# A change to a kernel

A Trainium2 kernel in raw Bass. Each change is traced through the code before it is run; then its result is given, and at the end why.

## The inputs

The reference program's inputs, by name, type and shape:

~~~text
x: float32 [4, 512, 128]
cond_1024: float32 [4, 128]
ctx_1024: float32 [4, 77, 128]
L0_xcond_attn1_wq: float32 [128, 1024]
L0_xcond_attn1_wk: float32 [128, 1024]
L0_xcond_attn1_wv: float32 [128, 1024]
L0_xcond_attn1_wo: float32 [1024, 128]
L0_xcond_attn1_bo: float32 [128]
L0_xcond_attn2_wq: float32 [128, 1024]
L0_xcond_attn2_wk: float32 [128, 1024]
L0_xcond_attn2_wv: float32 [128, 1024]
L0_xcond_attn2_wo: float32 [1024, 128]
L0_xcond_attn2_bo: float32 [128]
L0_xcond_ff_w1: float32 [128, 1024]
L0_xcond_ff_b1: float32 [1024]
L0_xcond_ff_w2: float32 [512, 128]
L0_xcond_ff_b2: float32 [128]
L0_xcond_norm1_w: float32 [128, 256]
L0_xcond_norm1_b: float32 [256]
L0_xcond_norm2_w: float32 [128, 256]
L0_xcond_norm2_b: float32 [256]
L0_xcond_norm3_w: float32 [128, 256]
L0_xcond_norm3_b: float32 [256]
L0_ffn_ln_g: float32 [128]
L0_ffn_ln_b: float32 [128]
L0_ffn_Wq: float32 [128, 1024]
L0_ffn_Wk: float32 [128, 1024]
L0_ffn_Wv: float32 [128, 1024]
L0_ffn_q_scale: float32 [16, 1, 64]
L0_ffn_k_scale: float32 [16, 1, 64]
L0_ffn_Wo: float32 [1024, 128]
L0_ffn_gate_w: float32 [128, 8]
L0_ffn_gate_b: float32 [8]
L0_ffn_w1: float32 [8, 128, 512]
L0_ffn_b1: float32 [8, 512]
L0_ffn_w2: float32 [8, 512, 128]
L0_ffn_b2: float32 [8, 128]
L1_xcond_W: float32 [128, 128]
L1_xcond_kernel: float32 [256, 384]
L1_xcond_recurrent_kernel: float32 [128, 384]
L1_xcond_bias: float32 [384]
L1_ffn_gate_w: float32 [8, 128]
L1_ffn_w1: float32 [8, 128, 512]
L1_ffn_w2: float32 [8, 512, 128]
~~~

## The kernel

This version passes the check below. Parts that the changes do not touch are left out, as marked.

~~~python
import math
from contextlib import ExitStack
import concourse.bass as bass
from concourse import mybir
F32 = mybir.dt.float32
BF16 = mybir.dt.bfloat16
U32 = mybir.dt.uint32
ALU = mybir.AluOpType
ACT = mybir.ActivationFunctionType
AX = mybir.AxisListType
P = 128
B = 4
S = 512
NT = S // P
CTX = 77
CPAD = 96
NP = 8
HD = 64
E = 8
FC = 4
# ... lines 21 to 28 left out
LATE = {"masks": 2 * P, "ones_half": P, "cond_t": B, "norm_w": 6 * P, "norm_b": 6, "ctx_t": B * CPAD, "ctx_k": 3 * P,
        "bo1_rows": P, "bo2_rows": P, "ffb2_rows": P, "ln_cols": 2, "g_rows": P, "b_rows": P, "qk_gain": 2 * NP,
# ... lines 31 to 35 left out
def layer_norm(nc, ln, name, src, eps_sb, ident, rows_out=None, cols_out=None, scale=None, shift=None,
               add_to=None, gain_rows=None, bias_rows=None, per=NT):
    n_tiles = B * per
    with ExitStack() as ctx:
# ... lines 40 to 42 left out
        std, rstd = sb("std", [P, n_tiles]), sb("rstd", [P, n_tiles])
        xn = rows_out if gain_rows is None and rows_out is not None else sb("xn", [P, n_tiles, P])
# ... lines 45 to 49 left out
        def _(dve):
# ... lines 51 to 56 left out
            last.then_inc(ln["aggr"].sem, 1)
            wait(dve, "sqrt", 1)
            dve.reciprocal(rstd[:], std[:]).then_inc(ln["rstd"].sem, 1)
            wait(dve, "rstd", 1)
            for b in range(B):
                for i in range(b * per, (b + 1) * per):
                    last = dve.tensor_scalar(xn[:, i, :], src[:, i // per * NT + i % per, :], mv[:, i, 0:1], rstd[:, i:i + 1], ALU.subtract,
                                             ALU.mult)
                last.then_inc(ln["xn"].sem, 1)
            if gain_rows is not None:
                wait(dve, "xn", B)
                dve.tensor_tensor(xn[:], xn[:], gain_rows, ALU.mult).then_inc(ln["gained"].sem, 1)
                wait(dve, "gained", 1)
                dve.tensor_tensor(xn[:], xn[:], bias_rows, ALU.add).then_inc(ln["biased"].sem, 1)
                wait(dve, "biased", 1)
                dve.tensor_tensor(rows_out[:], xn[:], add_to[:], ALU.add)
        @block.scalar
        def _(act):
            wait(act, "aggr", 1)
            act.activation(std[:], mv[:, :, 1], ACT.Sqrt, bias=eps_sb).then_inc(ln["sqrt"].sem, 1)
            if cols_out is not None:
                for b in range(B):
                    wait(act, "turned", b + 1)
                    act.activation(cols_out(b), tp[b][:, 0:per * P], ACT.Identity, bias=shift(b), scale=scale(b))
        if cols_out is not None:
            @block.tensor
            def _(pe):
                for b in range(B):
                    wait(pe, "xn", b + 1)
                    for j in range(per):
                        last = pe.transpose(tp[b][:, j * P:(j + 1) * P], xn[:, b * per + j, :], ident)
                    last.then_inc(ln["turned"].sem, 1)
    for what, n in (("stats", 1), ("aggr", 1), ("sqrt", 1), ("rstd", 1), ("xn", B), ("turned", B * (cols_out is not None)),
                    ("gained", gain_rows is not None), ("biased", gain_rows is not None)):
# ... lines 91 to 97 left out
def turns(eng, turn):
    for pair in range(NP):
        turn(pair)
def attention(nc, spent, name, h_cols, y, wqkv, wo, ident, out_bias=None, masks=None, norm=None, q_scale=1.0, on_pool=None):
    causal = masks is not None
    U = 2 * NT
# ... lines 104 to 111 left out
    with ExitStack() as ctx:
# ... lines 113 to 142 left out
        def _(sp):
            def turn(pair):
# ... lines 145 to 148 left out
            turns(sp, turn)
        @block.tensor
        def _(pe):
# ... lines 152 to 213 left out
            def turn(pair):
                for b in range(B):
                    it = pair * B + b
                    first = isinstance(pair, int) and it == 0
# ... lines 218 to 220 left out
                    if first:
# ... lines 222 to 224 left out
                    if norm is not None:
                        project_v(it, b)
                        if not first:
# ... lines 228 to 230 left out
                    if norm is None:
                        project_v(it, b)
                        if not first:
# ... lines 234 to 248 left out
            turns(pe, turn)
            project_out(NP * B - 1, NP - 1)
        @block.scalar
        def _(act):
# ... lines 253 to 283 left out
            def turn(pair):
# ... lines 285 to 317 left out
            turns(act, turn)
        @block.vector
        def _(dve):
# ... lines 321 to 340 left out
            def turn(pair):
                for b in range(B):
                    it = pair * B + b
                    first = isinstance(pair, int) and it == 0
# ... lines 345 to 351 left out
                    if not first:
# ... lines 353 to 376 left out
            turns(dve, turn)
            add_out(NP * B - 1, B - 1)
def first_causal(nc, spent, name, h_cols, y, wqkv, wo, ident, masks, norm, q_scale, kc, vc):
    U = 2 * B
# ... lines 381 to 667 left out
def context_attention(nc, spent, name, h_cols, y, keys, outs, s_outs, ident, out_bias):
# ... lines 669 to 672 left out
    with ExitStack() as ctx:
# ... lines 674 to 683 left out
        s_sc, s_top, s_shift, s_exp, s_total, s_rt, s_pn, s_pt, s_pte, s_po, s_y, s_y0, s_pad = (
            sem(n) for n in ("sc", "top", "shift", "exp", "total", "rt", "pn", "pt", "pte", "po", "y", "y0", "pad"))
# ... lines 686 to 695 left out
        def _(pe):
            def scores(i):
                for half in range(2):
                    u = 2 * i + half
                    wait_positive(pe, s_shift, u - 1)
# ... lines 701 to 732 left out
        def _(act):
            act.preload_act_table_set("natural_log_exp_and_others")
            for i in range(NTT + 2):
                if i < NTT:
                    for u in (2 * i, 2 * i + 1):
                        act.wait_ge(s_shift, u + 1)
# ... lines 739 to 756 left out
        def _(dve):
# ... lines 758 to 760 left out
            def shift(u):
# ... lines 762 to 764 left out
                dve.tensor_tensor(banks(shifted[:, u % 2, :]), scored(u), by_head, ALU.subtract).then_inc(s_shift, 1)
# ... lines 766 to 778 left out
            for u in range(2 * NTT + 2):
# ... lines 780 to 783 left out
                if u < 2 * NTT:
                    shift(u)
# ... lines 786 to 856 left out
def first_experts(nc, spent, name, h_cols, acc, gates, w1, b1, w2):
    RING = 3
    with ExitStack() as ctx:
# ... lines 860 to 868 left out
        s_up, s_gelu, s_down, s_acc = sem("up"), sem("gelu"), sem("down"), sem("acc")
# ... lines 870 to 879 left out
        def _(pe):
# ... lines 881 to 886 left out
            def second_product(e):
                wait_positive(pe, s_acc, e - 1)
# ... lines 889 to 908 left out
        def _(dve):
            for e in range(E):
                dve.wait_ge(s_down, e + 1)
                wait_positive(dve, s_acc, e)
# ... lines 913 to 916 left out
                last.then_inc(s_acc, 1)
def best_experts(nc, name, h_cols, h_rows, acc, gw, ident, numbers, scratch, w1, w2):
    NTT, UNITS, RING = B * NT, E * B, 8
    with ExitStack() as ctx:
# ... lines 921 to 936 left out
        first, turned, up, down = pb("first"), pb("turned"), pb("up"), pb("down")
        sums = [pb(f"sums{b}") for b in range(B)]
        s_w, s_fetch = [sem(f"w{k}") for k in range(2)], [sem(f"fetch{k}") for k in range(RING)]
        (s_copy, s_fill, s_numbers, s_lg, s_step, s_exp, s_tiles, s_tp, s_best, s_places, s_float, s_lists, s_slots, s_turn, s_tokens, s_up, s_gelu,
         s_down, s_result, s_spread, s_sums) = (
            sem(n) for n in ("copy", "fill", "numbers", "lg", "step", "exp", "tiles", "tp", "best", "places", "float", "lists", "slots", "turn", "tokens",
# ... lines 943 to 953 left out
        def _(pool):
            pool.wait_ge(s_copy, 16)
            pool.wait_ge(s_slots, B)
            for i, e, b in units:
                wait_positive(pool, s_turn, i - RING + 1)
# ... lines 959 to 962 left out
        def _(pe):
# ... lines 964 to 966 left out
            def turn_tokens(i, e, b):
                pe.wait_ge(s_fetch[i % RING], 16 * (i // RING + 1))
                wait_positive(pe, s_tokens, i - 1)
                pe.transpose(turned[:, i % 2 * P:i % 2 * P + P], fetched[:, i % RING, :], ident).then_inc(s_turn, 1)
# ... lines 971 to 991 left out
            for i in range(NTT):
                last = pe.matmul(first[:, i * E:(i + 1) * E], h_cols[:, i * P:(i + 1) * P], gw, start=True, stop=True)
# ... lines 994 to 1025 left out
        def _(dve):
            def spread_of(x):
                return x[:].rearrange("p (t a) -> p t a", a=1).broadcast_to([P, NTT, E])
            def take_tokens(i, e, b):
                dve.wait_ge(s_turn, i + 1)
# ... lines 1031 to 1045 left out
            dve.tensor_copy(logits[:], first[:, 0:NTT * E].rearrange("p (t e) -> p t e", e=E)).then_inc(s_step, 1)
# ... lines 1047 to 1174 left out
def recurrence(nc, x_t, score_w, gate_w, h_w, x_w, mask_l, mask_r, spread, h0_t, later):
    with ExitStack() as ctx:
# ... lines 1177 to 1184 left out
        def late_sem(n):
            return ctx.enter_context(nc.semaphore(f"bg_{n}"))
# ... lines 1187 to 1193 left out
        fill = sb("fill", 2 * P, BF16)
        ps_sg, ps_own, ps_tz = pb("ps_sg"), pb("ps_own"), pb("ps_tz")
        ps_s, ps_g, ps_t, ps_z = ps_sg[:, 0:P], ps_sg[:, P:2 * P], ps_tz[:, 0:P], ps_tz[:, P:2 * P]
        (s_init, s_load, s_table, s_score, s_ownmm, s_total, s_rcmm, s_zmm, s_max, s_exp, s_pt, s_rt, s_own, s_prer, s_thr, s_prez,
         s_thz, s_u, s_cin, s_cand, s_tz, s_onez, s_tc, s_h, s_olds, s_hist) = (
            sem(n) for n in ("init", "load", "table", "score", "ownmm", "total", "rcmm", "zmm", "max", "exp", "pt", "rt", "own",
                             "prer", "thr", "prez", "thz", "u", "cin", "cand", "tz", "onez", "tc", "h", "olds", "hist"))
        h_cols, x, y, g_rows, b_rows, gain, bias, ident = (later[n] for n in (
            "h_cols", "x", "y", "g_rows", "b_rows", "gain", "bias", "ident"))
        w1, b1, w2, wqkv, wo, kc, vc, masks, qk_gain, gw, gb_rows, b2 = (later[n] for n in (
            "w1", "b1", "w2", "wqkv", "wo", "kc", "vc", "masks", "qk_gain", "gate_w", "gate_b_rows", "b2"))
        bk_in, bk_pair, bk_turn, bk_out = pb("bg_in"), [pb("bg_pair0"), pb("bg_pair1")], pb("bg_turn"), pb("bg_out")
        RING = 3
        w1_sb, w2_sb, b1_sb = tile("w1", RING, FC * P), tile("w2", RING, FC, P), tile("b1", E, FC)
        u, sq, hid = tile("u", 3, S), tile("sq", 2, S), tile("hid", 2, S)
        half_gates = tile("half_gates", B * NT * E)
        s_w = [late_sem(f"w{i}") for i in range(RING)]
        s_b1, s_up, s_bu, s_bsq, s_poly, s_arg, s_bth, s_hid, s_down, s_acc = (
            late_sem(n) for n in ("b1", "up", "u", "sq", "poly", "arg", "th", "hid", "down", "acc"))
        xn = tile("xn", B, P)
        stats, mv, var, rstd, nshift, power = (tile(n, *k) for n, k in (
            ("stats", (B, 6)), ("mv", (B, 2)), ("var", (B,)), ("rstd", (B,)), ("shift", (B,)), ("power", (B,))))
# ... lines 1216 to 1223 stand in the diff
        qk_sq, ss, rn, rows = tile("qk_sq", 4, HD), tile("ss", 4), tile("rn", 4), tile("rows", 2 * P)
        q_sb, k_own, v_own = tile("q", P), tile("k_own", P), tile("v_own", 3, P)
        probs, o_sb = tile("probs", 2, S), tile("o", P)
        amax, asum, arsum, q_gain10, inverse = tile("amax", 2), tile("asum", 2), tile("arsum", 2), tile("q_gain10", NP), tile("inverse", 1)
        s_wa = [late_sem(f"wa{i}") for i in range(2)]
        (s_pj, s_asq, s_ss, s_av, s_rn, s_rows, s_qkt, s_aq, s_asc, s_amax, s_aexp, s_art, s_apn, s_apt, s_apte, s_val, s_oe, s_awo, s_add) = (
            late_sem(n) for n in ("pj", "asq", "ss", "av", "rn", "rows", "qkt", "aq", "asc", "amax", "aexp", "art", "apn", "apt", "apte",
                                  "val", "oe", "awo", "add"))
        block = ctx.enter_context(nc.Block())
        n_init = 16
        history = x_t
        C, U = E * FC, NP * B
        PACE = {1: 2, 2: 2, 3: 3}
# ... lines 1237 to 1251 stand in the diff
            return states[:, at + 2:at + 3 * B:3]
        def own_tiles(of, g):
            return of[:].rearrange("p (b t) d -> p b t d", t=NT)[:, :, g, :]
        def source(norm):
            return own_tiles(x if norm[1] == "i" else y, norm[0])
        def turned_probs(g, m):
            return u[:, 0:2, :] if PACE[g] == 2 and m % 2 else hid[:]
        def qk_bank(g):
            return bk_out if PACE[g] == 2 else bk_turn
        def chunks_at(t, first):
            for g, at in EXPERTS.items():
                if 0 <= t - at - first < C:
                    yield g, t - at - first, (g - 1) * C + t - at - first
        def units_at(t, stage):
            for g, at in ATTENTION.items():
                n, rest = divmod(t - at - STAGES[PACE[g]][stage], PACE[g])
                if rest == 0 and 0 <= n < U:
                    yield g, n, (g - 1) * U + n
        def norms_at(t, first):
            for at, norm in enumerate(NORMS):
                if t == FIRST[norm] + first:
                    yield at, norm
        def gating_at(t, first):
            for at, g in enumerate(GATING):
                if t == GATING[g] + first:
                    yield at, g
        def experts_at(t, first):
            for g, at in EXPERTS.items():
                e, rest = divmod(t - at - first, FC)
                if rest == 0 and 0 <= e < E:
                    yield g, e, (g - 1) * E + e
# ... lines 1283 to 1301 left out
        def _(pe):
# ... lines 1303 to 1312 left out
            def up(g, n, m):
                e, f = m // FC, n % FC
                wait_positive(pe, s_bu, m)
                if n == 0:
                    pe.wait_ge(s_rows, g * U)
                    pe.wait_ge(s_av, g * U)
                    pe.wait_ge(s_cols, g)
# ... lines 1320 to 1322 left out
            def down(g, n, m, half):
                e, f = m // FC, n % FC
                pe.wait_ge(s_hid, m + 1)
                if f == 0:
                    wait_positive(pe, s_acc, (e - 1) * B)
# ... lines 1328 to 1334 left out
            def project(g, n, m):
# ... lines 1336 to 1339 left out
                wait_positive(pe, s_bu, (g - 1) * C)
# ... lines 1341 to 1343 left out
            def turn_qk(g, n, m):
                pe.wait_ge(s_rows, m + 1)
                if PACE[g] == 2:
                    wait_positive(pe, s_add, m - 3)
                else:
                    wait_positive(pe, s_apte, 2 * (m - 2) + 2)
                    wait_positive(pe, s_xt, turned)
                wait_positive(pe, s_hid, (g - 1) * C)
# ... lines 1352 to 1354 left out
            def scores(g, n, m):
# ... lines 1356 to 1359 left out
                wait_positive(pe, s_acc, (g - 1) * E * B)
# ... lines 1361 to 1370 left out
            def turn_probs(g, n, m, j):
# ... lines 1372 to 1374 left out
                wait_positive(pe, s_xt, turned)
                if PACE[g] == 3 and j == 0:
# ... lines 1377 to 1381 left out
            def values(g, n, m):
# ... lines 1383 to 1386 left out
                if PACE[g] == 2:
# ... lines 1388 to 1395 left out
            def project_out(g, n, m):
                pe.wait_ge(s_oe, m + 1)
                pe.matmul(bk_out[:, P:2 * P], o_sb[:], wo_sb[:, m // B % 2, :], start=True, stop=True).then_inc(s_awo, 1)
            def turn_rows(at, norm):
                nonlocal turned
                pe.wait_ge(s_norm, B * at + B)
                pe.wait_ge(s_apte, taken)
                pe.wait_ge(s_aq, (taken + 1) // 2)
                if norm[1] == "i":
                    pe.wait_ge(s_hid, norm[0] * C)
                    turned += 1
                for j in range(B):
                    last = pe.transpose(bk_turn[:, j * P:(j + 1) * P], xn[:, j, :], ident)
                last.then_inc(s_turn, 1)
            def gate_logits(at, g):
                pe.wait_ge(s_cols, g)
                pe.wait_ge(s_aexp, 2 * g * U)
                for j in range(B):
                    last = pe.matmul(bk_pair[1][:, j * E:(j + 1) * E], tokens[:, j, g * P:(g + 1) * P], gw, start=True, stop=True)
                last.then_inc(s_lg, 1)
            def turn_gates(at, g):
                pe.wait_ge(s_gate, at + 1)
# ... lines 1418 to 1426 stand in the diff
                busy = False
                for g, n, m in chunks_at(t, 4):
                    down(g, n, m, 1)
                    busy = True
                for g, n, m in units_at(t, "turn"):
                    turn_qk(g, n, m)
                    busy = True
                for j in range(2):
# ... lines 1435 to 1440 stand in the diff
            def before_scores(t):
                busy = False
                for g, n, m in chunks_at(t, 0):
                    up(g, n, m)
                    busy = True
                for g, n, m in chunks_at(t, 3):
                    down(g, n, m, 0)
                    busy = True
                for g, n, m in units_at(t, "project"):
                    project(g, n, m)
                    busy = True
                for g, n, m in units_at(t, "out"):
                    project_out(g, n, m)
                    busy = True
                for g, n, m in units_at(t, "scores"):
                    scores(g, n, m)
                    busy = True
                for g, n, m in units_at(t, "values"):
                    values(g, n, m)
                    busy = True
                for at, norm in norms_at(t, 4):
                    if norm[1] != "h":
                        turn_rows(at, norm)
                        busy = True
                for at, g in gating_at(t, 5):
# ... lines 1466 to 1475 stand in the diff
            for t in range(S):
                if t:
                    pe.wait_ge(s_own, t)
                wait_positive(pe, s_xt, t // P)
                for c in range(4):
                    pe.matmul(ps_own[32 * c:32 * c + B, 0:96], x_t[:, B * t:B * (t + 1)], x_w[:, c, :], start=True, stop=False,
                              tile_position=(0, 32 * c), skip_group_check=True)
                busy = t and before_scores(t - 1)
                wait_positive(pe, s_u, t)
                pe.matmul(ps_s[:, 0:CTX + 1], mask_l, mask_r[:, 0:CTX + 1], start=True, stop=False, skip_group_check=True)
                if not busy:
                    wait_positive(pe, s_prez, t)
                    for i in range(6):
                        fill_in(2 * P, ps_tz)
                pe.wait_ge(s_h, t + 1)
                for b in range(B):
                    last = pe.matmul(ps_s[32 * b:32 * b + B, 0:CTX + 1], state(t), score_w[:, b, 0:CTX + 1], start=False, stop=True,
                                     tile_position=(0, 32 * b), skip_group_check=True)
                last.then_inc(s_score, 1)
                for c in range(4):
                    last = pe.matmul(ps_own[32 * c:32 * c + B, 0:P], state(t), h_w[:, c, :], start=False, stop=True,
                                     tile_position=(0, 32 * c), skip_group_check=True)
# ... lines 1498 to 1510 left out
        def _(act):
# ... lines 1512 to 1522 left out
                act.wait_ge(s_arg, m + 1)
                wait_positive(act, s_hid, m - 1)
                if n < 2:
                    act.wait_ge(s_add, g * U)
                act.activation((bk_turn, bk_out)[m % 2][:], sq[:, m % 2, :], ACT.Tanh).then_inc(s_bth, 1)
            def normalise(at, norm, j):
                act.wait_ge(s_rstd, 4 * at + 4)
                act.activation(xn[:, j, :], source(norm)[:, j, :], ACT.Identity, bias=nshift[:, j:j + 1],
                               scale=rstd[:, j:j + 1]).then_inc(s_norm, 1)
            def take_rows(at, norm):
                g, which = norm
                act.wait_ge(s_turn, 1 + sum(w != "h" for _, w in NORMS[:at]))
                if which == "g":
                    act.activation(tokens[:, :, g * P:(g + 1) * P], bk_turn[:].rearrange("p (b t) -> p b t", t=P), ACT.Identity,
                                   bias=bias, scale=gain).then_inc(s_cols, 1)
                else:
                    act.activation(x_t[:].rearrange("p (t b) -> p b t", b=B)[:, :, g * P:(g + 1) * P],
                                   bk_turn[:].rearrange("p (b t) -> p b t", t=P), ACT.Copy).then_inc(s_xt, 1)
            def gate_exponentials(at, g):
                act.wait_ge(s_gstep, 6 * at + 3)
                act.activation(expd[:], shifted[:], ACT.Exp).then_inc(s_gexp, 1)
            def take_gates(at, g):
# ... lines 1545 to 1551 stand in the diff
                wait_positive(act, s_ss, m)
                act.activation(qk_sq[:], bk_in[:, 0:2 * P].rearrange("p (h d) -> p h d", d=HD), ACT.Square).then_inc(s_asq, 1)
            def take_v(g, n, m):
                pair, b = divmod(n, B)
                if g == 3:
                    wait_positive(act, s_val, m - 2)
                act.activation(v_own[:, m % 3, :] if g == 3 else vc[:, pair, b, g, :], bk_in[:, 2 * P:3 * P], ACT.Copy).then_inc(s_av, 1)
            def take_qk(g, n, m):
                pair, b = divmod(n, B)
                act.wait_ge(s_qkt, m + 1)
                wait_positive(act, s_asc, 2 * m)
                act.activation(k_own[:] if g == 3 else kc[:, pair, b, g * P:(g + 1) * P], qk_bank(g)[:, P:2 * P], ACT.Copy,
                               scale=qk_gain[:, NP + pair:NP + pair + 1])
                act.activation(q_sb[:], qk_bank(g)[:, 0:P], ACT.Copy, scale=q_gain10[:, pair:pair + 1]).then_inc(s_aq, 1)
            def exponentials(g, n, m, j):
                act.wait_ge(s_amax, 2 * m + j + 1)
                wait_positive(act, s_apt, 2 * (m - 1) + j + 1)
                act.activation(probs[:, j, 0:(g + 1) * P], bk_pair[j][:, 0:(g + 1) * P], ACT.Exp, bias=amax[:, j:j + 1],
                               accum_out=asum[:, j:j + 1]).then_inc(s_aexp, 1)
            def take_turned(g, n, m, j):
                act.wait_ge(s_apt, 2 * m + j + 1)
                wait_positive(act, s_val, m - 1 if PACE[g] == 2 else m)
                if n < 2:
                    wait_positive(act, s_down, 2 * (g - 1) * C)
                act.activation(turned_probs(g, m)[:, j, 0:(g + 1) * P], bk_turn[:, 0:(g + 1) * P], ACT.Copy).then_inc(s_apte, 1)
            def take_out(g, n, m):
                act.wait_ge(s_val, m + 1)
                wait_positive(act, s_awo, m)
                act.activation(o_sb[:], bk_out[:, 0:P], ACT.Copy).then_inc(s_oe, 1)
            def after_exp(t):
                for g, n, m in chunks_at(t, 1):
                    square(g, n, m)
                for g, n, m in units_at(t, "squares"):
                    square_qk(g, n, m)
                for g, n, m in units_at(t, "turn"):
                    take_qk(g, n, m)
                for g, n, m in units_at(t, "out"):
                    take_out(g, n, m)
                for g, n, m in units_at(t, "probs0"):
                    take_turned(g, n, m, 0)
                for g, n, m in units_at(t, "exp1"):
                    if PACE[g] == 2:
                        exponentials(g, n, m, 1)
                for g, n, m in units_at(t, "probs1"):
                    if PACE[g] == 3:
                        take_turned(g, n, m, 1)
                for at, norm in norms_at(t, 3):
                    normalise(at, norm, 0)
# ... lines 1600 to 1605 stand in the diff
                for g, n, m in chunks_at(t, 0):
                    unit_input(g, n, m)
                for g, n, m in units_at(t, "squares"):
                    take_v(g, n, m)
                for g, n, m in units_at(t, "probs1"):
                    if PACE[g] == 2:
                        take_turned(g, n, m, 1)
                for g, n, m in units_at(t, "exp0"):
                    exponentials(g, n, m, 0)
                for g, n, m in units_at(t, "exp1"):
                    if PACE[g] == 3:
                        exponentials(g, n, m, 1)
                for at, norm in norms_at(t, 3):
                    normalise(at, norm, 2)
                    normalise(at, norm, 3)
# ... lines 1621 to 1628 stand in the diff
            act.wait_ge(s_b1, 16)
            act.activation(cand[:], th_r[:, 0:32], ACT.Exp).then_inc(s_table, 1)
            act.wait_ge(s_table, 1)
            for t in range(S):
                act.wait_ge(s_max, t + 1)
                act.activation(p[:, 0:CTX + 1], ps_s[:, 0:CTX + 1], ACT.Exp, bias=negmax[:, 0:1], accum_out=total[:, 0:1])\
                   .then_inc(s_exp, 1)
                after_exp(t)
                act.wait_ge(s_prer, t + 1)
                act.activation(th_r[:, 1:64:2], pre_r[:], ACT.Tanh, scale=0.5).then_inc(s_thr, 1)
                act.wait_ge(s_prez, t + 1)
                act.activation(th_z[:], pre_z[:], ACT.Tanh, scale=0.5).then_inc(s_thz, 1)
                act.wait_ge(s_cin, t + 1)
                act.activation(cand[:], c_in[:, 1:64:2], ACT.Tanh).then_inc(s_cand, 1)
                act.wait_ge(s_tz, t + 1)
                act.activation(factors[:, 2:3 * B:3], th_z_t[:, 0:B], ACT.Copy, bias=0.5, scale=-0.5).then_inc(s_onez, 1)
                after_candidate(t)
        @block.gpsimd
        def _(pool):
            def argument(g, n, m):
                pool.wait_ge(s_bsq, m + 1)
                pool.tensor_scalar(sq[:, m % 2, :], sq[:, m % 2, :], GELU_CUBE, GELU_LINEAR, ALU.mult, ALU.add).then_inc(s_poly, 1)
                pool.wait_ge(s_poly, m + 1)
                pool.tensor_tensor(sq[:, m % 2, :], sq[:, m % 2, :], u[:, m % 3, :], ALU.mult).then_inc(s_arg, 1)
            def norm_scales(at, norm):
                pool.wait_ge(s_aggr, B * at + B)
                wait_positive(pool, s_norm, B * at)
                pool.tensor_scalar(var[:], mv[:, :, 1], EPS, None, ALU.add).then_inc(s_rstd, 1)
                pool.wait_ge(s_rstd, 4 * at + 1)
                pool.tensor_tensor(rstd[:], var[:], power[:], ALU.pow).then_inc(s_rstd, 1)
                pool.wait_ge(s_rstd, 4 * at + 2)
# ... lines 1660 to 1673 stand in the diff
                wait_positive(pool, s_rows, m)
                pool.tensor_scalar(ss[:], ss[:], EPS_L2, None, ALU.add).then_inc(s_rn, 1)
                pool.wait_ge(s_rn, 2 * m + 1)
                pool.tensor_tensor(rn[:], ss[:], power[:], ALU.pow).then_inc(s_rn, 1)
            def scale_probs(g, n, m, j):
                pool.wait_ge(s_aexp, 2 * m + j + 1)
                pool.tensor_tensor(arsum[:, j:j + 1], asum[:, j:j + 1], inverse[:, 0:1], ALU.pow).then_inc(s_art, 1)
                pool.wait_ge(s_art, 2 * m + j + 1)
# ... lines 1682 to 1687 stand in the diff
                    for g, n, m in units_at(t, f"scale{j}"):
                        scale_probs(g, n, m, j)
                for g, n, m in units_at(t, "scales"):
# ... lines 1691 to 1703 stand in the diff
                pool.tensor_tensor(terms[:, 0:3 * B].rearrange("p (b k) -> p b k", k=3)[:, :, 1:3],
                                   state(t).rearrange("p (b a) -> p b a", a=1).broadcast_to([P, B, 2]),
                                   signs[:].rearrange("p (b k) -> p b k", k=2), ALU.mult).then_inc(s_olds, 1)
                if t:
                    pool.tensor_copy(history[:, (t - 1) * B:t * B], state(t)).then_inc(s_hist, 1)
                after_history(t)
            pool.wait_ge(s_h, S + 1)
            pool.tensor_copy(history[:, (S - 1) * B:S * B], state(S)).then_inc(s_hist, 1)
        @block.vector
        def _(dve):
            def hidden(g, n, m):
                dve.wait_ge(s_bth, m + 1)
                wait_positive(dve, s_down, 2 * (m - 1))
                dve.scalar_tensor_tensor(out=hid[:, m % 2, :], in0=(bk_turn, bk_out)[m % 2][:], scalar=1.0, in1=u[:, m % 3, :],
                                         op0=ALU.add, op1=ALU.mult).then_inc(s_hid, 1)
            def add_expert(g, e, m, j):
                dve.wait_ge(s_down, 2 * FC * (m + 1))
                if e:
                    dve.wait_ge(s_acc, (m - 1) * B + j + 1)
                else:
                    dve.wait_ge(s_y, g)
                    dve.wait_ge(s_gstep, 6 * g)
                at = j * NT + g
                dve.scalar_tensor_tensor(out=y[:, at, :], in0=bk_pair[m % 2][:, j * P:(j + 1) * P],
                                         scalar=half_gates[:, at * E + e:at * E + e + 1], in1=y[:, at, :],
                                         op0=ALU.mult, op1=ALU.add).then_inc(s_acc, 1)
            def statistics(at, norm, j):
                g, which = norm
# ... lines 1732 to 1738 stand in the diff
            def moments(at, norm, j):
                dve.wait_ge(s_stat, B * at + j + 1)
                wait_positive(dve, s_rstd, 4 * at)
                dve.bn_aggr(mv[:, j, :], stats[:, j, :]).then_inc(s_aggr, 1)
            def spread_rows(of):
                return of[:].rearrange("p (t a) -> p t a", a=1).broadcast_to([P, B, E])
            def gate_bias(at, g):
                dve.wait_ge(s_lg, at + 1)
                dve.tensor_tensor(logits[:], bk_pair[1][:, 0:B * E].rearrange("p (t e) -> p t e", e=E),
                                  gb_rows.rearrange("p (a e) -> p a e", a=1).broadcast_to([P, B, E]), ALU.add).then_inc(s_gstep, 1)
            def gate_maximum(at, g):
                dve.wait_ge(s_gstep, 6 * at + 1)
                dve.tensor_reduce(top[:], logits[:], axis=AX.X, op=ALU.max).then_inc(s_gstep, 1)
            def gate_shift(at, g):
                dve.wait_ge(s_gstep, 6 * at + 2)
                dve.tensor_tensor(shifted[:], logits[:], spread_rows(top), ALU.subtract).then_inc(s_gstep, 1)
            def gate_sums(at, g):
                dve.wait_ge(s_gexp, at + 1)
                dve.tensor_reduce(gsum[:], expd[:], axis=AX.X, op=ALU.add).then_inc(s_gstep, 1)
            def gate_reciprocals(at, g):
                dve.wait_ge(s_gstep, 6 * at + 4)
                dve.reciprocal(rgsum[:], gsum[:]).then_inc(s_gstep, 1)
            def gate_product(at, g):
                dve.wait_ge(s_gstep, 6 * at + 5)
                dve.tensor_tensor(gate[:], expd[:], spread_rows(rgsum), ALU.mult).then_inc(s_gate, 1)
            def gate_halves(at, g):
# ... lines 1765 to 1769 left out
                wait_positive(dve, s_rn, 2 * m)
                dve.tensor_reduce(ss[:], qk_sq[:], axis=AX.X, op=ALU.add).then_inc(s_ss, 1)
            def scale_rows(g, n, m):
                dve.wait_ge(s_rn, 2 * m + 2)
                dve.wait_ge(s_av, m + 1)
                wait_positive(dve, s_qkt, m)
                dve.tensor_tensor(rows[:].rearrange("p (h d) -> p h d", d=HD), bk_in[:, 0:2 * P].rearrange("p (h d) -> p h d", d=HD),
                                  rn[:].rearrange("p (h a) -> p h a", a=1).broadcast_to([P, 4, HD]), ALU.mult).then_inc(s_rows, 1)
            def maximum(g, n, m, j):
                dve.wait_ge(s_asc, 2 * m + j + 1)
                wait_positive(dve, s_aexp, 2 * (m - 1) + j + 1)
                dve.tensor_reduce(amax[:, j:j + 1], bk_pair[j][:, 0:(g + 1) * P], axis=AX.X, op=ALU.max, negate=True).then_inc(s_amax, 1)
            def add_out(g, n, m):
                pair, b = divmod(n, B)
                dve.wait_ge(s_awo, m + 1)
                at = b * NT + g
                if pair == 0:
                    dve.tensor_copy(y[:, at, :], bk_out[:, P:2 * P]).then_inc(s_add, 1)
                else:
                    dve.wait_ge(s_add, m - B + 1)
                    dve.tensor_tensor(y[:, at, :], y[:, at, :], bk_out[:, P:2 * P], ALU.add).then_inc(s_add, 1)
# ... lines 1791 to 1797 stand in the diff
                    add_out(g, n, m)
                for g, n, m in units_at(t, "max0"):
                    if PACE[g] == 3:
                        maximum(g, n, m, 0)
                for g, n, m in units_at(t, "max1"):
                    if PACE[g] == 2:
                        maximum(g, n, m, 1)
                for at, norm in norms_at(t, 0):
                    statistics(at, norm, 0)
                    statistics(at, norm, 1)
# ... lines 1808 to 1819 stand in the diff
                    if PACE[g] == 2:
                        maximum(g, n, m, 0)
                for g, n, m in units_at(t, "max1"):
                    if PACE[g] == 3:
                        maximum(g, n, m, 1)
                for at, norm in norms_at(t, 0):
                    statistics(at, norm, 2)
                    statistics(at, norm, 3)
# ... lines 1828 to 1834 stand in the diff
            dve.memset(power[:], -0.5).then_inc(s_init, 1)
            dve.memset(inverse[:], -1.0).then_inc(s_init, 1)
            dve.tensor_scalar(q_gain10[:], qk_gain[:, 0:NP], QK_SCALE, None, ALU.mult).then_inc(s_init, 1)
            dve.memset(total[:], 1.0).then_inc(s_init, 1)
            dve.memset(th_r[:], 0.0).then_inc(s_init, 1)
            dve.memset(terms[:], 0.0).then_inc(s_init, 1)
            dve.memset(factors[:, 0:3 * B:3], 0.0)
            dve.memset(factors[:, 1:3 * B:3], 1.0).then_inc(s_init, 1)
            dve.memset(signs[:, 0:2 * B:2], -1.0)
            dve.memset(signs[:, 1:2 * B:2], 1.0).then_inc(s_init, 1)
            dve.memset(fill[:], 1.0).then_inc(s_init, 1)
            dve.memset(ps_own[:], 0.0).then_inc(s_init, 1)
            dve.memset(ps_sg[:], 0.0).then_inc(s_init, 1)
            dve.memset(ps_z, 0.0)
            dve.memset(ps_t, 1.0).then_inc(s_init, 1)
            dve.memset(own[:], 0.0).then_inc(s_init, 1)
            halved = h_w[:, :, 32:64]
            dve.tensor_scalar(h_w[:, :, 96:P], h_w[:, :, 96:P], 0.5, None, ALU.mult).then_inc(s_init, 1)
            dve.tensor_scalar(halved, halved, 0.5, None, ALU.mult).then_inc(s_init, 1)
            dve.wait_ge(s_init, n_init)
            dve.wait_ge(s_load, 16)
            dve.tensor_copy(state(0), h0[:]).then_inc(s_h, 1)
# ... lines 1857 to 1926 left out
def program(nc, a, out):
    with ExitStack() as ctx:
        def sb(n, shape, dt=F32):
            return ctx.enter_context(nc.sbuf_tensor(n, shape, dt))
        ln = {n: Counted(ctx.enter_context(nc.semaphore(f"ln_{n}")))
              for n in ("stats", "aggr", "sqrt", "rstd", "xn", "turned", "gained", "biased")}
# ... lines 1933 to 1974 left out
        b_rows = c["b_rows"].rearrange("p (a d) -> p a d", a=1).broadcast_to([P, B * NT, P])
# ... lines 1976 to 1980 left out
        gain, bias = (lambda b: c["ln_cols"][:, 0:1]), (lambda b: c["ln_cols"][:, 1:2])
# ... lines 1982 to 1993 left out
        scale, shift = columns_of(0)
        layer_norm(nc, ln, "ln_b", y, eps, ident, cols_out=by_batch, scale=scale, shift=shift)
# ... lines 1996 to 2004 left out
        scale, shift = columns_of(1)
        layer_norm(nc, ln, "ln_c", y, eps, ident, cols_out=by_batch, scale=scale, shift=shift)
        context_attention(nc, spent, "cross", h_cols, y, cross_keys, cross_outs, s_outs, ident, c["bo2_rows"])
        cross.close()
        scale, shift = columns_of(2)
        layer_norm(nc, ln, "ln_d", y, eps, ident, cols_out=by_batch, scale=scale, shift=shift)
# ... lines 2011 to 2015 left out
        layer_norm(nc, ln, "ln_f", y, eps, ident, cols_out=by_batch, scale=gain, shift=bias)
        with ExitStack() as own:
# ... lines 2018 to 2022 left out
            layer_norm(nc, ln, "ln_g", y, eps, ident, scale=gain, shift=bias, per=HEAD, cols_out=lambda b: h_cols[:, b * S:b * S + HEAD * P])
# ... lines 2024 to 2027 left out
            layer_norm(nc, ln, "ln_h", y, eps, ident, rows_out=first_tiles(x), add_to=first_tiles(x), gain_rows=g_rows[:, 0:B, :],
                       bias_rows=b_rows[:, 0:B, :], per=1)
# ... lines 2030 to 2033 left out
            layer_norm(nc, ln, "ln_i", x, eps, ident, scale=one, shift=zero, per=1,
# ... lines 2035 to 2039 left out
            later = {"h_cols": h_cols[:], "x": x, "y": y, "g_rows": g_rows[:, 0:B, :],
                     "b_rows": b_rows[:, 0:B, :], "gain": c["ln_cols"][:, 0:1], "bias": c["ln_cols"][:, 1:2], "ident": ident,
# ... lines 2042 to 2046 left out
        layer_norm(nc, ln, "ln_j", x, eps, ident, rows_out=y, cols_out=by_batch, scale=one, shift=zero)
# ... lines 2048 to 2053 left out
def laid_out(np, i):
# ... lines 2055 to 2078 left out
    a["b_rows"] = np.broadcast_to(f["L0_ffn_ln_b"], (P, P))
# ... lines 2080 to 2124 left out
~~~

## The check

Each version is built for the chip and then run in the instruction-level simulator with its race detector on. The run must end, and the outputs must be finite and agree with the reference within bounds. A version can fail by a data race, a semaphore race, a deadlock, NaN or inf, wrong values, a read of memory that it has not written, or a refusal by the build. The simulator fills memory that was never written with NaN and refuses most reads of bytes that still belong to an earlier tile.

## Change 1, to the kernel above

~~~diff
--- before.py
+++ after.py
@@ -1216,8 +1216,8 @@
         logits, shifted, expd, gate = (tile(n, B, E) for n in ("logits", "shifted", "expd", "gate"))
         top, gsum, rgsum = (tile(n, B) for n in ("top", "gsum", "rgsum"))
         gates_t = ctx.enter_context(nc.sbuf_tensor("bg_gates_t", [E, B * P], F32))
-        s_stat, s_aggr, s_rstd, s_norm, s_gain, s_x, s_turn, s_cols, s_xt = (
-            late_sem(n) for n in ("stat", "aggr", "rstd", "norm", "gain", "x", "turn", "cols", "xt"))
+        s_stat, s_aggr, s_rstd, s_norm, s_gain, s_shift, s_x, s_turn, s_cols, s_xt = (
+            late_sem(n) for n in ("stat", "aggr", "rstd", "norm", "gain", "shift", "x", "turn", "cols", "xt"))
         s_lg, s_gstep, s_gexp, s_gate, s_gt, s_gte, s_b2, s_y = (
             late_sem(n) for n in ("lg", "gstep", "gexp", "gate", "gt", "gte", "b2", "y"))
         wa_sb, wo_sb = tile("wa", 2, 3, P), tile("wo", 2, P)
@@ -1237,15 +1237,15 @@
         ATTENTION, GATING, EXPERTS = {1: 0}, {}, {}
         for g in (1, 2, 3):
             if g > 1:
-                ATTENTION[g] = EXPERTS[g - 1] + C + (5 if PACE[g] == 2 else 2)
+                ATTENTION[g] = EXPERTS[g - 1] + C + (3 if PACE[g] == 2 else 1)
             GATING[g] = ATTENTION[g] + PACE[g] * (U - 1) + 10
-            EXPERTS[g] = GATING[g] + 5
+            EXPERTS[g] = GATING[g] + (7 if g < 3 else 6)
         STAGES = {2: {"project": 0, "squares": 1, "scales": 1, "rows": 2, "turn": 2, "scores": 3, "max0": 4, "exp0": 4, "max1": 5, "exp1": 5,
                       "scale0": 5, "scale1": 6, "probs0": 6, "probs1": 7, "values": 8, "out": 9, "add": 10},
                   3: {"project": 0, "squares": 1, "scales": 2, "rows": 3, "turn": 3, "scores": 4, "max0": 5, "exp0": 5, "max1": 6, "exp1": 6,
                       "scale0": 6, "scale1": 7, "probs0": 7, "probs1": 8, "values": 8, "out": 9, "add": 10}}
         NORMS = [(g, n) for g in (1, 2, 3) for n in "ghi"]
-        FIRST = {n: {"g": GATING[n[0]], "h": EXPERTS[n[0]] + C + 7, "i": EXPERTS[n[0]] + C + 13}[n[1]] for n in NORMS}
+        FIRST = {n: {"g": GATING[n[0]], "h": EXPERTS[n[0]] + C + 5, "i": EXPERTS[n[0]] + C + 11}[n[1]] for n in NORMS}
         tokens = h_cols.rearrange("p (b s) -> p b s", s=S)
         def state(t):
             at = t % 2 * 3 * B
@@ -1418,9 +1418,9 @@
                 for j in range(B):
                     last = pe.transpose(bk_pair[1][0:E, j * P:(j + 1) * P], gate[:, j, :], ident)
                 last.then_inc(s_gt, 1)
-            def gate_biases(at, g):
+            def gate_biases(at, g, pair):
                 pe.wait_ge(s_gte, at + 1)
-                for j in range(B):
+                for j in (2 * pair, 2 * pair + 1):
                     last = pe.matmul(bk_pair[1][:, j * P:(j + 1) * P], gates_t[:, j * P:(j + 1) * P], b2, start=True, stop=True)
                 last.then_inc(s_b2, 1)
             def after_own(t):
@@ -1435,6 +1435,12 @@
                     for g, n, m in units_at(t, f"probs{j}"):
                         turn_probs(g, n, m, j)
                         busy = True
+                for at, g in gating_at(t, 9):
+                    turn_gates(at, g)
+                    busy = True
+                for at, g in gating_at(t, 10):
+                    gate_biases(at, g, 1)
+                    busy = True
                 if not busy:
                     wait_positive(pe, s_prez, t)
                     fill_in(2 * P, ps_tz)
@@ -1466,10 +1472,7 @@
                     gate_logits(at, g)
                     busy = True
                 for at, g in gating_at(t, 9):
-                    turn_gates(at, g)
-                    busy = True
-                for at, g in gating_at(t, 10):
-                    gate_biases(at, g)
+                    gate_biases(at, g, 0)
                     busy = True
                 return busy
             pe.wait_ge(s_init, n_init)
@@ -1545,7 +1548,7 @@
                 act.wait_ge(s_gt, at + 1)
                 act.activation(gates_t[:], bk_pair[1][0:E, :], ACT.Copy).then_inc(s_gte, 1)
             def take_biases(at, g):
-                act.wait_ge(s_b2, at + 1)
+                act.wait_ge(s_b2, 2 * at + 2)
                 act.activation(own_tiles(y, g), bk_pair[1][:].rearrange("p (b d) -> p b d", d=P), ACT.Copy).then_inc(s_y, 1)
             def square_qk(g, n, m):
                 act.wait_ge(s_pj, m + 1)
@@ -1600,6 +1603,8 @@
                     normalise(at, norm, 1)
                 for at, g in gating_at(t, 7):
                     gate_exponentials(at, g)
+                for at, g in gating_at(t, 9):
+                    take_gates(at, g)
             def after_candidate(t):
                 for g, n, m in chunks_at(t, 2):
                     tangent(g, n, m)
@@ -1621,8 +1626,6 @@
                 for at, norm in norms_at(t, 4):
                     if norm[1] != "h":
                         take_rows(at, norm)
-                for at, g in gating_at(t, 9):
-                    take_gates(at, g)
                 for at, g in gating_at(t, 10):
                     take_biases(at, g)
             act.wait_ge(s_init, n_init)
@@ -1660,14 +1663,14 @@
                 pool.tensor_tensor(nshift[:], mv[:, :, 0], rstd[:], ALU.mult).then_inc(s_rstd, 1)
                 pool.wait_ge(s_rstd, 4 * at + 3)
                 pool.tensor_scalar(nshift[:], nshift[:], -1.0, None, ALU.mult).then_inc(s_rstd, 1)
+            def shift_rows(at, g):
+                pool.tensor_tensor(own_tiles(x, g), own_tiles(x, g), b_rows, ALU.add).then_inc(s_shift, 1)
             def gain_rows(at, norm):
                 pool.wait_ge(s_norm, B * at + B)
                 pool.tensor_tensor(xn[:], xn[:], g_rows, ALU.mult).then_inc(s_gain, 1)
-            def shift_rows(at, norm):
-                pool.wait_ge(s_gain, 2 * norm[0] - 1)
-                pool.tensor_tensor(xn[:], xn[:], b_rows, ALU.add).then_inc(s_gain, 1)
             def add_rows(at, norm):
-                pool.wait_ge(s_gain, 2 * norm[0])
+                pool.wait_ge(s_gain, norm[0])
+                pool.wait_ge(s_shift, norm[0])
                 pool.tensor_tensor(own_tiles(x, norm[0]), own_tiles(x, norm[0]), xn[:], ALU.add).then_inc(s_x, 1)
             def qk_norms(g, n, m):
                 pool.wait_ge(s_ss, m + 1)
@@ -1682,6 +1685,14 @@
                 row = probs[:, j, 0:(g + 1) * P]
                 pool.tensor_scalar(row, row, arsum[:, j:j + 1], None, ALU.mult).then_inc(s_apn, 1)
             def after_history(t):
+                for at, norm in norms_at(t, 4):
+                    if norm[1] == "h":
+                        gain_rows(at, norm)
+                for at, norm in norms_at(t, 5):
+                    if norm[1] == "h":
+                        add_rows(at, norm)
+                for at, g in gating_at(t, 5):
+                    shift_rows(at, g)
                 for g, n, m in chunks_at(t, 2):
                     argument(g, n, m)
                 for j in range(2):
@@ -1691,13 +1702,6 @@
                     qk_norms(g, n, m)
                 for at, norm in norms_at(t, 2):
                     norm_scales(at, norm)
-                for at, norm in norms_at(t, 4):
-                    if norm[1] == "h":
-                        gain_rows(at, norm)
-                        shift_rows(at, norm)
-                for at, norm in norms_at(t, 5):
-                    if norm[1] == "h":
-                        add_rows(at, norm)
             pool.wait_ge(s_init, n_init)
             for t in range(S):
                 pool.wait_ge(s_h, t + 1)
@@ -1732,7 +1736,7 @@
                 if which == "g":
                     dve.wait_ge(s_add, g * U)
                 elif which == "h":
-                    dve.wait_ge(s_acc, g * E * B)
+                    dve.wait_ge(s_acc, g * E * B - B + j + 1)
                 else:
                     dve.wait_ge(s_x, g)
                 dve.bn_stats(stats[:, j, :], source(norm)[:, j, :]).then_inc(s_stat, 1)
@@ -1791,7 +1795,12 @@
             def before_maximum(t):
                 for j in range(B):
                     for g, e, m in experts_at(t, 8 + j):
-                        add_expert(g, e, m, j)
+                        if e < E - 1:
+                            add_expert(g, e, m, j)
+                for j in range(2):
+                    for g, e, m in experts_at(t, 8 + j):
+                        if e == E - 1:
+                            add_expert(g, e, m, 2 * j)
                 for g, n, m in units_at(t, "rows"):
                     scale_rows(g, n, m)
                 for g, n, m in units_at(t, "add"):
@@ -1808,12 +1817,16 @@
                 for at, norm in norms_at(t, 1):
                     moments(at, norm, 0)
                     moments(at, norm, 1)
-                for first, do in ((6, gate_bias), (7, gate_shift), (8, gate_sums), (9, gate_product)):
+                for first, do in ((6, gate_bias), (7, gate_shift), (8, gate_reciprocals), (9, gate_halves)):
                     for at, g in gating_at(t, first):
                         do(at, g)
             def before_gates(t):
                 for g, n, m in chunks_at(t, 3):
                     hidden(g, n, m)
+                for j in range(2):
+                    for g, e, m in experts_at(t, 8 + j):
+                        if e == E - 1:
+                            add_expert(g, e, m, 2 * j + 1)
                 for g, n, m in units_at(t, "squares"):
                     sum_squares(g, n, m)
                 for g, n, m in units_at(t, "max0"):
@@ -1828,7 +1841,7 @@
                 for at, norm in norms_at(t, 1):
                     moments(at, norm, 2)
                     moments(at, norm, 3)
-                for first, do in ((6, gate_maximum), (8, gate_reciprocals), (9, gate_halves)):
+                for first, do in ((6, gate_maximum), (7, gate_sums), (8, gate_product)):
                     for at, g in gating_at(t, first):
                         do(at, g)
             dve.memset(p[:], 0.0).then_inc(s_init, 1)
~~~

### Trace

1. Hunks in order.
 - Semaphore `s_shift`, named `bg_shift`, is added.
 - ATTENTION, EXPERTS and FIRST offsets change.
 - `gate_biases` splits into two pairs of columns in `bk_pair[1]`, with two `s_b2` increments per group.
 - PE `after_own` gains `turn_gates` (9) and pair 1 (10). `before_scores` keeps pair 0 (9).
 - `take_biases` waits for `2 * at + 2`. `take_gates` moves to `after_exp`.
 - Pool: `shift_rows` now adds `b_rows` to x at gating 5. `add_rows` waits for `s_gain` and `s_shift`, and the gain/add block moves to the front of `after_history`.
 - DVE: the "h" statistics wait per j, the last expert's four adds fall in two steps, and the gate chain is compressed.

2. Schedule numbers, with C = 32 and U = 32. Old: ATTENTION 0, 114, 225; GATING 72, 186, 328; EXPERTS 77, 191, 333. New: ATTENTION 0, 79+32+3 = 114, 193+32+1 = 226; GATING 72, 186, 226+93+10 = 329; EXPERTS 79, 193, 335. FIRST for h is 116, 230, 372 and for i is 122, 236, 378, all as before. `take_rows` for i runs at 126, 240, 382, ahead of the PE waits on `s_xt` at t = 128, 256, 384. NORMS stays in time order (72, 116, 122, 186, 230, 236, 329, 372, 378), so counters such as `B * at` keep their meaning.

3. Last expert adds. e = 7 with `8 + j` gives t = EXPERTS+36 and +37. For g = 1: at t = 115, j = 0 runs in `before_maximum` and j = 1 in `before_gates`; at t = 116, j = 2 and then j = 3. The expert e = 6 adds run at 111..114, so the increments keep j order. Does statistics(116) read y too early? Its wait is `g * E * B - B + j + 1`, that is 29, 30, 31, 32. Values 29 and 30 are reached at 115, 31 by the j = 2 add placed earlier in `before_maximum(116)`, and 32 by j = 3, placed before statistics 2 and 3 in `before_gates`. Only DVE increments `s_acc`, and the Trainium skill's PSUM page calls its queue strict FIFO, so each count names one add. No self-deadlock.

4. Could those adds starve? They wait for `s_down >= 2 * FC * (m + 1)`. The last `down` half 1 is at EXPERTS+31+4 = 114, issued before the add at 115. For g = 2 the downs end at 228 and the adds are at 229 and 230. Satisfied.

5. Does closer attention overlap expert banks? Group 2: last `up` 110, `project` 114, guarded by `s_bu >= 32`. `turn_qk` at 116 writes `bk_out` and waits `s_hid >= 32` (last hidden 113). Scores at 117 wait `s_acc >= 32`, reached at 116. Group 3: last up 224, project 226 waits `s_bu >= 64`; turn at 229 waits `s_hid >= 64` (hidden 227); scores at 230 wait `s_acc >= 64`. The last add is in DVE `before_gates(230)`, and `before_scores(230)` is called in PE trip 231, so no cycle forms. `take_turned` with n < 2 waits for `s_down >= 128` before it overwrites hid. Each reuse has its own wait.

6. Group 3 moved by one step against i2. `turn_rows` at 240 writes `bk_turn`. Attention turns there are at 229+3n (238, 241), probs0 at 233+3n (239, 242), probs1 at 234+3n (240, 243). Before it, `after_own(240)` issues `turn_probs` for m = 66, j = 1; ACT takes it in `after_exp(240)`. `pe.wait_ge(s_apte, taken)` is in front of the transposes; the update of `taken` is left out. If it counts issued turns it is 134, and ACT's `take_qk` for m = 67 (238) precedes that increment on its in-order queue. The next `turn_qk` (241) waits `s_xt` for `turned`, met by `take_rows` in `after_candidate(240)`, which needs only the PE transposes already issued. No cycle among printed lines.

7. Gate chain, G = GATING. G+6: bias makes `s_gstep` 6at+1, maximum +2. G+7: shift waits +2 and gives +3; ACT exponentials in `after_exp` wait +3; sums in `before_gates` wait `s_gexp` and give +4. G+8: reciprocals wait +4 and give +5; product waits +5 and increments `s_gate`. G+9: halves; its wait lines are left out, but it still follows the product. Can sums block ACT? `after_exp(G+7)` precedes ACT's `s_prer` wait and needs only the shift already issued. That order is sound.

8. Gate transposes. PE `after_own(G+9)` waits `s_gate >= at + 1`, from DVE G+8. ACT `after_exp(G+9)` waits `s_gt`, writes `gates_t` and increments `s_gte`. Pair 0 in `before_scores(G+9)` and pair 1 in `after_own(G+10)` both wait `s_gte >= at + 1`. `s_b2` reaches 2, 4, 6; `take_biases` waits 2, 4, 6. Could it read half a bank? The wait needs both pairs, and PE matmuls complete in order. Each matmul has `start=True` on its own columns; clearing bits leaves pair 0's data in place, and nothing accumulates there.

9. Who else touches `bk_pair[1]` in G+9..G+10? Attention scores are long over. Down for e = 0 starts at G+10 (g = 3: G+9) and, by the parity `add_expert` reads, uses `bk_pair[0]`; e = 1 starts four chunks later at G+14 (G+13), formerly G+12. The body of `down` is left out, but the distance from the G+10 `take_biases` grows. First add at G+15 (G+14) waits `s_y >= g` and `s_gstep >= 6g`.

10. Pool `shift_rows` has no wait. Who accesses x tile g at G+5? The printed recurrence users of x are `add_rows` and the i statistics and normalise, all later for that g; earlier groups use other tiles. x was filled before this block. `own_tiles(x, g)` and `b_rows` are both [P, 4, 128] in SBUF fp32. The sum x + b + xn·g equals the old value up to rounding.

11. Removed wait: the old `shift_rows` waited for `s_gain` odd counts. Now `s_gain` rises once per g and `add_rows` waits `norm[0]`; `s_shift` likewise reaches g at G+5 (77, 191, 334), before add at 121, 235, 377. These waits cover the Q7 rule about consecutive Pool instructions. The i normalise rewrites xn only after `s_x` leads through statistics, so the read of xn is over. `gain_rows` at 120 waits for normalise of ACT step 119, no cycle.

12. Name `bg_shift`: a tile is also called "shift", but "u", "rstd" and "rows" already serve as both tile and semaphore names. The printed recurrence semaphores now number 79; the full total cannot be formed.

13. Weighing: no fault was met. The riskiest access is the unguarded `shift_rows` write of x, closed by `pool.wait_ge(s_shift, norm[0])` and by the absence of any earlier reader of that tile in the block; next is the group 3 shift against `turn_rows`, resting on `pe.wait_ge(s_apte, taken)`. The forecast is that the version passes.

Verdict before the run: it passes the check (chance of passing: 86 in 100).

### Result

The version passed the check. It also gave the right result on a Trainium2 chip.

## Why change 1 passed

A near version deadlocked:

~~~text
DeadlockException: Deadlock detected!
simulate(): machine quiescent with 52 timeline(s) still parked — deadlock:
  core 0 I-11336: parked on SemWait { wait: SyncWait { sync_type: semaphore, id: 179, ant_name: Some("bg_pj"), wait_mode: sem_ge_imm, wait_value: Some(36), wait_reg: None }, receive_overhead_ns: 0 }
  core 0 I-18608: parked on SemWait { wait: SyncWait { sync_type: semaphore, id: 121, ant_name: Some("gru_exp"), wait_mode: sem_ge_imm, wait_value: Some(117), wait_reg: None }, receive_overhead_ns: 29 }
[cut]
~~~

From that version to this one:

~~~diff
--- before.py
+++ after.py
@@ -1240,5 +1240,5 @@
                 ATTENTION[g] = EXPERTS[g - 1] + C + (3 if PACE[g] == 2 else 1)
             GATING[g] = ATTENTION[g] + PACE[g] * (U - 1) + 10
-            EXPERTS[g] = GATING[g] + 7
+            EXPERTS[g] = GATING[g] + (7 if g < 3 else 6)
         STAGES = {2: {"project": 0, "squares": 1, "scales": 1, "rows": 2, "turn": 2, "scores": 3, "max0": 4, "exp0": 4, "max1": 5, "exp1": 5,
                       "scale0": 5, "scale1": 6, "probs0": 6, "probs1": 7, "values": 8, "out": 9, "add": 10},
@@ -1737,5 +1737,5 @@
                     dve.wait_ge(s_add, g * U)
                 elif which == "h":
-                    dve.wait_ge(s_acc, g * E * B)
+                    dve.wait_ge(s_acc, g * E * B - B + j + 1)
                 else:
                     dve.wait_ge(s_x, g)
~~~

The easiest place to break is the DVE order at t = 116. The last expert's adds now run as j = 0 and 1 at t = 115, and as j = 2 in `before_maximum(116)` and j = 3 in `before_gates(116)`. `statistics` for j = 0 and 1 runs in `before_maximum(116)`. With `dve.wait_ge(s_acc, g * E * B)` it needs 32, but increment 32 stands behind it on the same queue. VectorE is strict FIFO (the Trainium skill's PSUM page), so it never arrives. The passing line `g * E * B - B + j + 1` asks for 29 and 30, already issued at t = 115.

The near message fits: I-18608 waits for `gru_exp` 117, the exponential of step 116, likely starved because the maximum of that step is behind the stuck statistics. `bg_pj` 36 needs unit 35, projected only at t = 120.

The other hunk closes a second hang, one that the near run did not reach. With `GATING[g] + 7`, EXPERTS[3] = 336, FIRST of i3 = 379 and `turn_rows` is due at 383. `before_scores(383)` is called in PE trip 384, after `wait_positive(pe, s_xt, t // P)` asks for 3, which only those rows can give. With 6 the call is `before_scores(382)`, in trip 383. That the 336 version would hang there is traced, not run alone.

The trace in hindsight. The forecast was right. Step 3 decided it: it ran the four adds against the waits 29 to 32 and excluded the self-wait that stopped the near version. Step 2 gave the `s_xt` order with correct numbers, but did not say that `before_scores(t - 1)` runs one trip late, which leaves the margin at a single step.

Step 12 is false: "The printed recurrence semaphores now number 79"; the printed lines give 26 + 3 + 10 + 10 + 8 + 2 + 19 = 78.

Step 6 rested on the left-out update of `taken`, and step 9 on the left-out body of `down`. The pass shows no deadlock or race from either in the simulator; the unwaited `shift_rows` write of x in step 10 also ran clean, there and with a right result on the chip.

To carry over. When work on one in-order queue is split across slots of a step, check that no wait there needs an increment issued later on that queue. When a schedule offset moves, recompute the trip in which each producer is really issued, including calls made with `t - 1`, against waits at the head of that trip.
